# A change to a kernel

A Trainium2 kernel in raw Bass. Each change is traced through the code before it is run; then its result is given, and at the end why.

## The inputs

From the reference program:

~~~python
kernel_name = 'mk_recurrent_d1_jaxref_r8_9c4b99'
~~~

The reference program's inputs, by name, type and shape:

~~~text
L0_attn_u: float32 [2, 1024, 512]
L0_attn_Lambda_ri: float32 [64, 2]
L0_attn_p_ri: float32 [64, 2]
L0_attn_q_ri: float32 [64, 2]
L0_attn_Vc_ri: float32 [64, 64, 2]
L0_attn_Ct_ri: float32 [1, 64, 2]
L0_attn_Bp: float32 [64, 1]
L0_attn_D: float32 [1]
L0_attn_log_step: float32 [1]
L0_ffn_w1: float32 [1376, 512]
L0_ffn_w3: float32 [1376, 512]
L0_ffn_w2: float32 [512, 1376]
L0_ffn_lora_A1: float32 [16, 512]
L0_ffn_lora_B1: float32 [1376, 16]
L0_ffn_lora_A3: float32 [16, 512]
L0_ffn_lora_B3: float32 [1376, 16]
L0_ffn_lora_A2: float32 [16, 1376]
L0_ffn_lora_B2: float32 [512, 16]
~~~

## The kernel

This version passes the check below. Parts that the changes do not touch are left out, as marked.

~~~python
from contextlib import ExitStack
import numpy as np
import concourse.bass as bass
from concourse import mybir
ALU = mybir.AluOpType
ACT = mybir.ActivationFunctionType
F32 = mybir.dt.float32
F32R = mybir.dt.float32r
P = 128
D = 512
HID = 1376
R = 16
LORA_SCALE = 2.0
ROWS = 2048
NS = 64
BLK = 512
NBLK = ROWS // BLK
RT = BLK // P
DC = D // P
HT = (HID + P - 1) // P
EPS = 1e-5
COS, MASK, SIGN, MINUS_HALF, EULER, MINUS_ONE, EPSILON, EYE = 0, 4, 6, 7, 9, 10, 14, 16
MINUS_LOG_STEP, TWO_OVER_STEP, MINUS_RE, MINUS_IM = 0, 1, 2, 3
def hs(j):
    return min(P, HID - j * P)
PAIRED_FROM = 3
def group(t):
    if t < PAIRED_FROM:
        return t, hs(t)
    t0 = t - (t - PAIRED_FROM) % 2
    return t0, hs(t0) + hs(t0 + 1)
def group_end(t):
    return t if t < PAIRED_FROM else group(t)[0] + 1
def part_chunks(t):
    if t < PAIRED_FROM:
        return range(DC)
    h = t - group(t)[0]
    return range(h * DC // 2, (h + 1) * DC // 2)
def part_cols(t):
    return len(part_chunks(t)) * group(t)[1]
LINE = 256
def tile_units(t0):
    return -(-group(t0)[1] * 4 // LINE) * LINE // 4
JOINT = HT - 2
LAST = HID - (HT - 1) * P
APART = P // 2
SHARED = LAST - APART
JOINT_COLS = 2 * group(JOINT)[1]
JOINT_HI = {1: 0, 3: P + LAST}
JOINT_GATE, JOINT_LAST, JOINT_UP = (0, 2 * P + 2 * P), (P, 3 * P + 2 * P), (2 * P, 4 * P + 2 * P)
JOINT_APART = 3 * P
def up_units():
    tail = np.arange(JOINT * P, HID)
    return np.concatenate([np.arange(JOINT * P), tail[P + APART:], tail[:P], tail[P:P + APART]])
def w13_starts():
    at, top = {}, 0
    for t0 in sorted({group(t)[0] for t in range(HT)}):
        if t0 == JOINT:
            at[1, t0] = top
            top += DC * 2 * JOINT_COLS * 4
            continue
        for kind in (1, 3):
            at[kind, t0] = top
            top += 2 * DC * tile_units(t0) * 4
    return at, top
W13_AT, W13_BYTES = w13_starts()
PART_AT = [sum(part_cols(u) for u in range(t)) for t in range(HT)]
ST_COLS = 2 * D + HID
MV_COLS = 2 * HID + D
LORA_COLS = ST_COLS + MV_COLS
A_COL = {1: 0, 3: D, 2: 2 * D}
B_COL = {1: ST_COLS, 3: ST_COLS + HID, 2: ST_COLS + 2 * HID}
FIRST_COLS = {1: 2 * D, 3: 2 * D + 2 * P}
LORA_FIRST = 2 * D + 4 * P
LANES_ST, LANES_MV = ST_COLS * R // P, MV_COLS * R // P
STACK = ((1, 0), (0, 1), (0, 0))
STACK_STEP = P // R
FACTORS_BY_DVE = 832
PLAIN = {1: 1, 3: 1, 2: -1}
A_FIRST = {1: 0, 3: D}
FOLD_FIRST = [(1, 0), (3, 0), (1, 1), (3, 1)]
def folds(place, j):
    if j == 0 or j == HT - 1:
        return []
    if j == 1:
        return {"gate": [(2, 0), (1, 2)], "up": [(3, 2), (1, 3)], "down": [(2, 1)]}[place]
    if j == 2:
        return {"gate": [(1, 4)], "up": [(3, 3), (3, 4)], "down": [(2, 2)]}[place]
    if place == "down":
        return [(2, j)] if j < HT - 2 else [(2, HT - 2), (2, HT - 1)]
    return [(1 if place == "gate" else 3, j + 2)] if j < HT - 2 else []
FOLDS = FOLD_FIRST + [f for j in range(HT) for p in ("gate", "up", "down") for f in folds(p, j)]
FOLD_NO = {f: n for n, f in enumerate(FOLDS)}
POOL_LO = [(1, 3), (3, 3), (3, 4)]
DVE_LO = [f for f in FOLDS if f not in POOL_LO]
NORM_AT_FIRST = {(HT - 1, "up"): (0,), (HT - 1, "down"): (1,), "out": (2, 3)}
SPLIT_AT_FIRST = {(HT - 1, "down"): (0,), "out": (1, 2, 3)}
NORM_AT = {(5, "down"): (0,), (6, "down"): (1,), (7, "down"): (2,), (8, "down"): (3,), "out": ()}
SPLIT_AT = {(6, "down"): (0,), (7, "down"): (1,), (8, "down"): (2,), (9, "down"): (3,), "out": ()}
MOMENTS_AT_FIRST = {(4, "down"): (0,), (5, "down"): (1,), (6, "down"): (2, 3)}
MOMENTS_AT = {(r, "down"): (r,) for r in range(RT)}
RECIPROCAL_AT = [(2, "down"), (3, "down")]
KAPPA_AT, KROW_AT = (5, "gate"), (6, "down")
TOEPLITZ_AT = (9, "up")
def spare_uses():
    uses = [("fold", f) for f in FOLD_FIRST] + [("B",)]
    for j in range(HT):
        for place in ("gate", "up", "down"):
            uses += [("fold", f) for f in folds(place, j)]
            if (j, place) == KAPPA_AT:
                uses.append(("kappa",))
            if (j, place) == KROW_AT:
                uses.append(("krow",))
    return uses
def spare_table():
    table, count = {}, [0, 0]
    for n, use in enumerate(spare_uses()):
        table[use] = (n % 2, count[n % 2])
        count[n % 2] += 1
    for c in (0, 1):
        table["conv", 0, c] = (c, count[c])
    return table
SPARE = spare_table()
def spare(b, use, first):
    if first:
        return SPARE[use]
    bank, n = SPARE["conv", 0, use[2]]
    return bank, n + b
def s4_constants():
    L = D
# ... lines 131 to 139 left out
    powers = np.tile([-0.5, -0.5, np.e, -1.0, -1.0, -1.0, -1.0, EPS, EPS], (P, 1))
# ... lines 141 to 147 left out
def build(nc, x, xT, w1, w3, w2, lora, lora_st, lora_mv, s4_lanes, s4_vc, s4_bp, s4_scalars, trig, lanes, dft, outT):
    ctx = ExitStack()
    with ctx:
        base = (nc.sbuf_base + 63) // 64 * 64
        def at(name, shape, off, dt=F32):
            return nc.alloc_sbuf_tensor_at(name, shape, dt, offset=base + off)
        top = [0]
        def put(name, shape, dt=F32, line=32):
            off = (top[0] + line - 1) // line * line
            top[0] = off + int(np.prod(shape[1:])) * 4
            return at(name, shape, off, dt)
# ... lines 159 to 167 left out
        lst = put("lora_stack", [P, LORA_COLS], F32R)
# ... lines 169 to 190 left out
        lr = at("lora_first", [P, LORA_FIRST], W13_AT[1, 7])
        spread = at("lora_spread", [P, LANES_ST + LANES_MV], W13_AT[3, 3])
        spread_hl = at("lora_spread_split", [P, 2, LANES_ST + LANES_MV], W13_AT[1, 5], F32R)
        s4_tile = 5
        top[0] = w2f_off + s4_tile * 2 * D * 4
# ... lines 196 to 206 left out
        xres = at("xres", [P, half_res + DC * BLK], lora_off)
        gate = at("gate", [P, 2, BLK], lora_off + DC * BLK * 4)
        rows_next = at("rows_next", [P, 2, D], lora_off + (DC + 2) * BLK * 4)
        scale_rows = at("scale_rows", [P, 2, BLK], lora_off + (DC + 4) * BLK * 4)
# ... lines 211 to 213 left out
        k_dram = nc.dram_tensor("k_scratch", [P, P + D], F32, kind="Internal")
        scales_dram = nc.dram_tensor("scales_scratch", [2, BLK], F32, kind="Internal")
        def bank(name):
            return ctx.enter_context(nc.psum_tensor(name, [P, BLK], F32))
        h1, h3 = bank("h1"), bank("h3")
        sp = [bank("spare0"), bank("spare1")]
        f = [bank(f"f{i}") for i in range(DC)]
        conv = [sp[0], sp[1], h3, h1]
        OUT_ORDER, LAST_ORDER = (3, 2, 1, 0), (3, 0, 1, 2)
        HALVES = (slice(0, BLK // 2), slice(BLK // 2, BLK))
        last_halves = (conv[LAST_ORDER[3]], f[LAST_ORDER[0]])
        def sem(name):
            return ctx.enter_context(nc.semaphore(name))
        x_in = [sem(f"x_in{i}") for i in range(RT)]
        rows_in = [sem(f"rows_in{i}") for i in range(2)]
        raw_in = [sem(f"raw_in{i}") for i in range(6)]
        lora_in, const_in = sem("lora_in"), sem("const_in")
        spread_in, stack_in, stack_cleared = sem("spread_in"), sem("stack_in"), sem("stack_cleared")
        s4_in, trig_in, bvec_in, dft_in = sem("s4_in"), sem("trig_in"), sem("bvec_in"), sem("dft_in")
        res0_in, res_in = sem("res0_in"), sem("res_in")
        scale_rows_in, tz_in = sem("scale_rows_in"), sem("tz_in")
        out_done, scales_stored, k_stored = sem("out_done"), sem("scales_stored"), sem("k_stored")
        stats_done, stats_seen, moments_ready = sem("stats_done"), sem("stats_seen"), sem("moments_ready")
        eps_added, rstd_ready, shift_step, shift_ready = map(sem, ("eps_added", "rstd_ready", "shift_step", "shift_ready"))
        first_eps, first_rstd, first_shift = sem("first_eps"), sem("first_rstd"), sem("first_shift")
        half_set, factors_dve, factors_pool = sem("half_set"), sem("factors_dve"), sem("factors_pool")
        xn_ready, xt_turned = sem("xn_ready"), sem("xt_turned")
        scaled, normed = sem("scaled"), sem("normed")
        xhi_done, xlo_done = sem("xhi_done"), sem("xlo_done")
        fold_ready, fold_added, whi_done = sem("fold_ready"), sem("fold_added"), sem("whi_done")
        wlo_done, wlo_pool = sem("wlo_done"), sem("wlo_pool")
        spread_hi, spread_lo = sem("spread_hi"), sem("spread_lo")
        spare_free = [sem("spare_free0"), sem("spare_free1")]
        h1_ready, h3_ready, silu_done, g_done = map(sem, ("h1_ready", "h3_ready", "silu_done", "g_done"))
        ghi_done, glo_done, g_used = map(sem, ("ghi_done", "glo_done", "g_used"))
        shared_moved, apart_moved, ups_added = sem("shared_moved"), sem("apart_moved"), sem("ups_added")
        g_cleared, table_loaded = sem("g_cleared"), sem("table_loaded")
# ... lines 251 to 261 left out
        def joint_lows(j):
            c0, c1 = part_chunks(j)[0], part_chunks(j)[-1] + 1
            n = SHARED + P
            return [(joint[:, c0:c1, JOINT_LAST[1] + LAST:JOINT_LAST[1] + LAST + n], slice(0, n),
                     joint[:, c0:c1, JOINT_HI[3]:JOINT_HI[3] + n]),
                    (joint[:, c0:c1, JOINT_APART + APART:JOINT_APART + P], slice(n, n + APART),
                     joint[:, c0:c1, JOINT_APART:JOINT_APART + APART])]
        def w13_tile(kind, j, hl):
            t0 = group(j)[0]
            if t0 == JOINT:
                s = (JOINT_GATE if kind == 1 else JOINT_UP)[hl]
                return joint[:, :, s:s + P]
            n = DC * tile_units(t0)
            s = W13_AT[kind, t0] // 4 + hl * n
            u = (j - t0) * P
            return w13[:, s:s + n].rearrange("p (c u) -> p c u", c=DC)[:, :, u:u + P]
        def folded(kind, j, hl):
            if kind == 2:
                return w2f[0:hs(j), j, hl, :]
            t0, units = group(j)
            chunks = part_chunks(j)
            if t0 == JOINT:
                s = JOINT_HI[kind] if hl == 0 else JOINT_GATE[1]
                return joint[:, chunks[0]:chunks[-1] + 1, s:s + units]
            n = DC * tile_units(t0)
            s = W13_AT[kind, t0] // 4 + hl * n
            return w13[:, s:s + n].rearrange("p (c u) -> p c u", c=DC)[:, chunks[0]:chunks[-1] + 1, 0:units]
        def raw_slot(kind, j):
            return (kind - 1) * 2 + j % 2
        def raw_tile(kind, j):
            s = raw_slot(kind, j)
            if kind == 2:
                return raw[0:hs(j), s, :]
            return raw[:, s, 0:part_cols(j)].rearrange("p (c u) -> p c u", u=group(j)[1])
        def fold_cols(kind, j):
            return D if kind == 2 else part_cols(j)
        def wait_split(eng, kind, j):
            if (kind, j) in POOL_LO:
                eng.wait_ge(wlo_pool, POOL_LO.index((kind, j)) + 1)
            else:
                eng.wait_ge(wlo_done, DVE_LO.index((kind, j)) + 1)
        def resid(par, c):
            return xres[:, bass.ds(par * half_res + c * BLK, BLK)]
        def gate_last(n):
            return gate[:, n, :] if n < 2 else rows_next[:, n - 2, :]
        def row_tile(b, r):
            if isinstance(b, int) and b < 2:
                return (xn, rows_1)[b][:, r, :]
            return rows_next[:, r % 2, :]
        def wait_residual(eng, b):
            if isinstance(b, int) and b == 0:
                eng.wait_ge(res0_in, 16)
            else:
                eng.wait_ge(res_in, 16 * b)
        def wait_group(eng, kind, j):
            for t in range(group(j)[0], group_end(j) + 1):
                wait_split(eng, kind, t)
        block = ctx.enter_context(nc.Block())
        @block.sync
        def _(sync):
            def load_rows(b, pair):
                src = x[bass.ds(b * BLK, BLK), :].rearrange("(p r) d -> p r d", r=RT)[:, 2 * pair:2 * pair + 2, :]
                if isinstance(b, int) and b < 2:
                    dst = rows_1[:, 2 * pair:2 * pair + 2, :]
                else:
                    sync.wait_ge(stats_done, b * RT + 2 * pair)
                    dst = rows_next[:, :, :]
                sync.dma_start(dst, src).then_inc(rows_in[pair], 16)
            def store_scales(b):
                sync.wait_ge(shift_ready, b * (RT // 2))
                sync.dma_start(scales_dram[:, :].rearrange("k (p r) -> p k r", r=RT), scales[:, :, :]) \
                    .then_inc(scales_stored, 16)
            def spread_scales(b):
                sync.wait_ge(scales_stored, 16 * b)
                row = bass.AP(tensor=scales_dram, offset=0, ap=[[0, P], [BLK, 2], [1, BLK]])
                sync.dma_start(scale_rows[:, :, :], row).then_inc(scale_rows_in, 16)
            def load_raw(kind, j):
                if j >= 2:
                    wait_split(sync, kind, j - 2)
                if kind == 2:
                    src = w2[j * P:j * P + hs(j), :]
                else:
                    src = (w1 if kind == 1 else w3)[:, PART_AT[j]:PART_AT[j] + part_cols(j)]
                s = raw_slot(kind, j)
                dst = raw[0:hs(j), s, :] if kind == 2 else raw[:, s, 0:part_cols(j)]
                sync.dma_start(dst, src).then_inc(raw_in[s], 16)
            def load_residual(b, par):
                dst = xres[:, bass.ds(par * half_res, DC * BLK)].rearrange("p (c r) -> p c r", c=DC)
                src = xT[:, :, bass.ds(b * BLK, BLK)]
                sync.dma_start(dst, src).then_inc(res0_in if isinstance(b, int) and b == 0 else res_in, 16)
            def store(b, par):
                for n, c in enumerate(OUT_ORDER):
                    sync.wait_ge(res_done, b * DC + n + 1)
                    sync.dma_start(outT[c * P:(c + 1) * P, bass.ds(b * BLK, BLK)], resid(par, c)).then_inc(out_done, 16)
            def load_tile(r):
                sync.dma_start(xn[:, r, :], x[r * P:(r + 1) * P, :]).then_inc(x_in[r], 16)
            load_tile(0)
            sync.wait_ge(factors_dve, 1)
            sync.wait_ge(factors_pool, 1)
            sync.dma_start(lr[0:P:STACK_STEP, :], lora).then_inc(lora_in, 16)
            sync.dma_start(lane_c[:, :], lanes).then_inc(const_in, 16)
            load_raw(1, 0)
            load_tile(3)
            load_raw(3, 0)
            sync.dma_start(spread[:, 0:LANES_ST], lora_st).then_inc(spread_in, 16)
            sync.dma_start(spread[:, LANES_ST:LANES_ST + LANES_MV], lora_mv).then_inc(spread_in, 16)
            for kind, j in FOLD_FIRST[2:] + [(2, 0)]:
                load_raw(kind, j)
            sync.dma_start(lane_d[:, :], s4_lanes).then_inc(s4_in, 16)
            sync.dma_start(scal[:, :], s4_scalars.to_broadcast([P, 2])).then_inc(s4_in, 16)
            sync.dma_start(bp_sb[:, :], s4_bp).then_inc(bvec_in, 16)
            sync.dma_start(vc_sb[:, :], s4_vc).then_inc(bvec_in, 16)
            sync.wait_ge(spread_lo, 1)
            sync.wait_ge(stack_cleared, 2)
            for n, (st, mv) in enumerate(STACK):
                for hl, cols, lane_cols in ((st, slice(0, ST_COLS), slice(0, LANES_ST)),
                                            (mv, slice(ST_COLS, LORA_COLS), slice(LANES_ST, LANES_ST + LANES_MV))):
                    sync.dma_start(lst[n:P:STACK_STEP, cols].bitcast(F32).rearrange("r (k c) -> r k c", k=P // R),
                                   spread_hl[:, hl, lane_cols].bitcast(F32)).then_inc(stack_in, 16)
            early = [(1, 2), (3, 2), (1, 3), (2, 1), (3, 3)]
            for kind, j in early[:2]:
                load_raw(kind, j)
            sync.dma_start(trig_sb[:, :, :].rearrange("p a l -> p (a l)"), trig.to_broadcast([P, 2 * D])) \
                .then_inc(trig_in, 16)
            for kind, j in early[2:]:
                load_raw(kind, j)
            sync.dma_start(dft_sb[:, :, :], dft).then_inc(dft_in, 16)
            later = [f_ for f_ in FOLDS[len(FOLD_FIRST):] if f_ not in early + [(2, 0)]]
            for kind, j in later[:6]:
                load_raw(kind, j)
            load_rows(1, 0)
            load_rows(1, 1)
            sync.wait_ge(xt_turned, RT)
            load_residual(1, 1)
            for kind, j in later[6:]:
                load_raw(kind, j)
            store_scales(1)
            sync.wait_ge(fold_ready, len(FOLDS))
            spread_scales(1)
            load_residual(0, 0)
# ... lines 402 to 410 left out
            b, par = NBLK - 1, (NBLK - 1) % 2
            parts = [(c, slice(0, BLK)) for c in LAST_ORDER[:3]] + [(LAST_ORDER[3], cols) for cols in HALVES]
            for i, (c, cols) in enumerate(parts):
                sync.wait_ge(res_done, b * DC + i + 1)
                sync.dma_start(outT[c * P:(c + 1) * P, b * BLK + cols.start:b * BLK + cols.stop], resid(par, c)[:, cols]) \
                    .then_inc(out_done, 16)
            sync.wait_ge(out_done, (NBLK * DC + 1) * 16)
        @block.scalar
        def _(act):
            def fold_hi(kind, j):
                act.wait_ge(fold_added, FOLD_NO[kind, j] + 1)
                if (kind, j) == (1, rows_tile):
                    act.wait_ge(stats_done, 2 * RT)
                nc.scalar.copy(folded(kind, j, 0), raw_tile(kind, j)).then_inc(whi_done, 1)
            def rows_hi(r):
                act.wait_ge(xt_turned, r + 1)
                nc.scalar.copy(xt[:, 0, 0, :, r * P:(r + 1) * P],
                               f[r][:, :].rearrange("p (c u) -> p c u", c=DC)).then_inc(xhi_done, 1)
            def next_hi(b, c, par):
                act.wait_ge(normed, (b - 1) * DC + c + 1)
                nc.scalar.copy(xt[:, par, 0, c, :], xnt[:, par, 1, c, :]).then_inc(xhi_done, 1)
            def hidden(b, j):
                t = b * HT + j
                act.wait_ge(h1_ready, t + 1)
                if not (isinstance(b, int) and t == 0):
                    act.wait_ge(glo_done, t)
                if j == HT - 1:
                    nc.scalar.activation(g[0:LAST, :], h1[0:LAST, :], ACT.Silu).then_inc(silu_done, 1)
                    if not isinstance(b, int) or b > 0:
                        act.wait_ge(g_done, b * HT)
                    nc.scalar.copy(ups[APART:LAST, :], h1[LAST:P, :]).then_inc(shared_moved, 1)
                    return
                nc.scalar.activation(g[:, :], h1[:, :], ACT.Silu).then_inc(silu_done, 1)
            def move_apart(b):
                act.wait_ge(h3_ready, b * HT + HT)
                nc.scalar.copy(ups[0:APART, :], h3[APART:P, :]).then_inc(apart_moved, 1)
            def hidden_hi(b, j):
                t = b * HT + j
                if j == HT - 1:
                    move_apart(b)
                act.wait_ge(g_done, t + 1)
                if j > 0:
                    act.wait_ge(g_used, b * (HT - 1) + j)
                elif not isinstance(b, int) or b > 0:
                    act.wait_ge(f_ready, b * DC)
                nc.scalar.copy(ghl[:, 0, :], g[:, :]).then_inc(ghi_done, 1)
            def rows_norm(r):
                act.wait_ge(first_shift, r + 1)
                nc.scalar.activation(xn[:, r, :], xn[:, r, :], ACT.Identity, bias=scales[:, 1, r:r + 1],
                                     scale=scales[:, 0, r:r + 1]).then_inc(xn_ready, 1)
            def last_gate(b):
                act.wait_ge(res_done, b * DC)
                for n, c in enumerate(LAST_ORDER):
                    act.wait_ge(f_ready, b * DC + n + 1)
                    nc.scalar.activation(gate_last(n), f[c][:, :], ACT.Silu).then_inc(gate_done, 1)
            def out_gate(b):
                for n, c in enumerate(OUT_ORDER):
                    e = b * DC + n
                    act.wait_ge(f_ready, e + 1)
                    if n >= 2 or not isinstance(b, int) or b > 0:
                        act.wait_ge(res_done, e - 1)
                    nc.scalar.activation(gate[:, n % 2, :], f[c][:, :], ACT.Silu).then_inc(gate_done, 1)
            def body(b, par_next, first, last):
                norm_at = NORM_AT_FIRST if first else NORM_AT
                for j in range(HT):
                    for place in ("gate", "up", "down"):
# ... lines 477 to 497 left out
                        if first and (j, place) == KROW_AT:
# ... lines 499 to 503 left out
                            act.sem_inc(spare_free[SPARE[("krow",)][0]], 1)
                        if first and (j, place) == TOEPLITZ_AT:
                            act.wait_ge(tz_in, 16)
                            nc.scalar.copy(tzs[:, 0, :], tz[:, :]).then_inc(tz_hi, 1)
# ... lines 508 to 516 left out
            nc.scalar.activation(g[:, P:P + 1], g[:, 0:1], ACT.Silu).then_inc(table_loaded, 1)
            nc.scalar.copy(lst[:, ST_COLS:LORA_COLS], g[:, 0:1].to_broadcast([P, MV_COLS])).then_inc(stack_cleared, 1)
            rows_norm(0)
            rows_norm(1)
            fold_hi(1, 0)
            rows_hi(0)
            act.wait_ge(spread_in, 32)
            nc.scalar.copy(spread_hl[:, 0, :], spread[:, :]).then_inc(spread_hi, 1)
            rows_norm(2)
            rows_hi(1)
# ... lines 527 to 529 left out
            rows_hi(3)
            fold_hi(1, 1)
            fold_hi(3, 1)
            hidden(0, 0)
            act.wait_ge(b_ready, 1)
            nc.scalar.copy(bvec[:, :], sp[SPARE[("B",)][0]][:, 0:2]).then_inc(b_copied, 1)
            act.wait_ge(b_copied, 1)
            act.sem_inc(spare_free[SPARE[("B",)][0]], 1)
            body(0, 1, True, False)
            with act.Fori(1, NBLK - 1) as b:
                body(b, (b + 1) % 2, False, False)
            body(NBLK - 1, None, False, True)
        @block.vector
        def _(dve):
            def fold_add(kind, j):
                n = FOLD_NO[kind, j]
                bk = SPARE["fold", (kind, j)][0]
                dve.wait_ge(raw_in[raw_slot(kind, j)], 16 * (j // 2 + 1))
                dve.wait_ge(fold_ready, n + 1)
                rt = raw_tile(kind, j)
                low = sp[bk][0:rt.shape[0], 0:fold_cols(kind, j)]
                if kind != 2:
                    low = low.rearrange("p (c u) -> p c u", u=group(j)[1])
                nc.vector.scalar_tensor_tensor(out=rt, in0=low,
                                               scalar=LORA_SCALE, in1=rt, op0=ALU.mult, op1=ALU.add) \
                    .then_inc(fold_added, 1)
                dve.wait_ge(fold_added, n + 1)
                dve.sem_inc(spare_free[bk], 1)
            def fold_lo(kind, j):
                if (kind, j) in POOL_LO:
                    return
                dve.wait_ge(whi_done, FOLD_NO[kind, j] + 1)
                if kind == 3 and j >= JOINT:
                    for part, (low, units, high) in enumerate(joint_lows(j)):
                        ins = nc.vector.tensor_tensor(low, raw_tile(kind, j)[:, :, units], high.bitcast(F32), ALU.subtract)
                    ins.then_inc(wlo_done, 1)
                    return
                nc.vector.tensor_tensor(folded(kind, j, 1), raw_tile(kind, j), folded(kind, j, 0).bitcast(F32),
                                        ALU.subtract).then_inc(wlo_done, 1)
            def rows_moments(b, r):
                i = b * RT + r
                if isinstance(b, int) and b == 0:
                    dve.wait_ge(x_in[r], 16)
                else:
                    dve.wait_ge(rows_in[r // 2], 16 * b)
                nc.vector.bn_stats(stats[:, r % 2, :], row_tile(b, r)).then_inc(stats_done, 1)
                dve.wait_ge(stats_done, i + 1)
                dve.sem_inc(stats_seen, 1)
                nc.vector.bn_aggr(moments[:, r, :], stats[:, r % 2, :]).then_inc(moments_ready, 1)
            def rows_first(r):
                rows_moments(0, r)
                dve.wait_ge(moments_ready, r + 1)
                nc.vector.tensor_scalar(scales[:, 0, r:r + 1], moments[:, r, 1:2], EPS, None, ALU.add).then_inc(first_eps, 1)
            def rows_lo(r):
                dve.wait_ge(xhi_done, r + 1)
                nc.vector.tensor_tensor(xt[:, 0, 1, :, r * P:(r + 1) * P],
                                        f[r][:, :].rearrange("p (c u) -> p c u", c=DC),
                                        xt[:, 0, 0, :, r * P:(r + 1) * P].bitcast(F32),
                                        ALU.subtract).then_inc(xlo_done, 1)
            def next_shift(b, c, par):
                dve.wait_ge(scaled, (b - 1) * DC + c + 1)
                part = xnt[:, par, 1, c, :]
                nc.vector.tensor_tensor(part, part, scale_rows[:, 1, :], ALU.add).then_inc(normed, 1)
            def next_lo(b, c, par):
                dve.wait_ge(xhi_done, b * DC + c + 1)
                nc.vector.tensor_tensor(xt[:, par, 1, c, :], xnt[:, par, 1, c, :],
                                        xt[:, par, 0, c, :].bitcast(F32), ALU.subtract).then_inc(xlo_done, 1)
            def hidden_mul(b, j):
                t = b * HT + j
                dve.wait_ge(silu_done, t + 1)
                dve.wait_ge(h3_ready, t + 1)
                if j == HT - 1:
                    dve.wait_ge(shared_moved, b + 1)
                    dve.wait_ge(apart_moved, b + 1)
                    nc.vector.tensor_tensor(ups[0:APART, :], ups[0:APART, :], h3[0:APART, :], ALU.add).then_inc(ups_added, 1)
                    dve.wait_ge(ups_added, b + 1)
                    nc.vector.tensor_tensor(g[0:LAST, :], g[0:LAST, :], ups[:, :], ALU.mult).then_inc(g_done, 1)
                    return
                nc.vector.tensor_tensor(g[:, :], g[:, :], h3[:, :], ALU.mult).then_inc(g_done, 1)
            def hidden_lo(b, j):
                t = b * HT + j
                dve.wait_ge(ghi_done, t + 1)
                nc.vector.tensor_tensor(ghl[:, 1, :], g[:, :], ghl[:, 0, :].bitcast(F32),
                                        ALU.subtract).then_inc(glo_done, 1)
            def last_sum(b, par):
                steps = [(n, conv[c], slice(0, BLK)) for n, c in enumerate(LAST_ORDER[:3])]
                steps += [(3, out, cols) for out, cols in zip(last_halves, HALVES)]
                wait_residual(dve, b)
                for i, (n, out, cols) in enumerate(steps):
                    part = gate_last(n)[:, cols]
                    dve.wait_ge(gate_done, b * DC + n + 1)
                    dve.wait_ge(conv_ready, b * DC + i + 1)
                    nc.vector.tensor_tensor(part, part, out[:, cols], ALU.mult).then_inc(conv_used, 1)
                    dve.wait_ge(conv_used, b * DC + i + 1)
                    sum_ = resid(par, LAST_ORDER[n])[:, cols]
                    nc.vector.tensor_tensor(sum_, sum_, part, ALU.add).then_inc(res_done, 1)
            def out_sum(b, par):
                for n, c in enumerate(OUT_ORDER):
# ... lines 628 to 687 left out
            dve.wait_ge(spread_hi, 1)
            nc.vector.tensor_tensor(spread_hl[:, 1, :], spread[:, :], spread_hl[:, 0, :].bitcast(F32), ALU.subtract) \
                .then_inc(spread_lo, 1)
            rows_lo(1)
            fold_lo(3, 0)
            rows_lo(2)
            rows_lo(3)
            fold_add(1, 1)
            fold_add(3, 1)
            fold_lo(1, 1)
            fold_lo(3, 1)
            hidden_mul(0, 0)
            body(0, 0, 1, True, False)
            with dve.Fori(1, NBLK - 1) as b:
                body(b, b % 2, (b + 1) % 2, False, False)
            body(NBLK - 1, (NBLK - 1) % 2, None, False, True)
        @block.tensor
        def _(pe):
            def take(b, use, first):
                bk, n = spare(b, use, first)
                if not isinstance(n, int) or n > 0:
                    pe.wait_ge(spare_free[bk], n)
                return sp[bk]
            def fold(kind, j):
                bankt = take(0, ("fold", (kind, j)), True)
                plain = j <= PLAIN[kind]
                a, bc = (A_FIRST[kind], FIRST_COLS[kind]) if plain else (A_COL[kind], B_COL[kind])
                fac = lr if plain else lst
                if (kind, j) == FOLDS[len(FOLD_FIRST)]:
                    pe.wait_ge(stack_in, 2 * len(STACK) * 16)
                if kind == 2:
                    mm = pe.matmul(bankt[0:hs(j), :], fac[:, a + j * P:a + j * P + hs(j)], fac[:, bc:bc + D],
                                   start=True, stop=True)
                else:
                    t0, units = group(j)
                    for n, c in enumerate(part_chunks(j)):
                        mm = pe.matmul(bankt[:, n * units:(n + 1) * units], fac[:, a + c * P:a + (c + 1) * P],
                                       fac[:, bc + t0 * P:bc + t0 * P + units], start=True, stop=True)
                mm.then_inc(fold_ready, 1)
            def turn_rows(r):
                pe.wait_ge(xn_ready, r + 1)
                for c in range(DC):
                    mm = pe.transpose(f[r][:, c * P:(c + 1) * P], xn[:, r, c * P:(c + 1) * P], lane_c[:, EYE:EYE + P])
                mm.then_inc(xt_turned, 1)
            def three(out, w, m, start, stop):
                pe.matmul(out, w[1], m[0], start=start, stop=False)
                pe.matmul(out, w[0], m[1], start=False, stop=False)
                return pe.matmul(out, w[0], m[0], start=False, stop=stop)
            def hidden(b, par, j, kind, out, rows=slice(0, BLK)):
                for c in range(DC):
                    if j == 0 and kind == 1 and not (isinstance(b, int) and b == 0):
                        pe.wait_ge(xlo_done, b * DC + c + 1)
                    mm = three(out[:, rows], [w13_tile(kind, j, hl)[:, c, :] for hl in (0, 1)],
                               [xt[:, par, hl, c, rows] for hl in (0, 1)], c == 0, c == DC - 1)
                return mm
            def hidden_last(b, par):
                for c in range(DC):
                    mm = three(h1[:, :], [joint[:, c, s:s + P] for s in JOINT_LAST],
                               [xt[:, par, hl, c, :] for hl in (0, 1)], c == 0, c == DC - 1)
                mm.then_inc(h1_ready, 1)
            def hidden_apart(b, par):
                for c in range(DC):
                    for hl in (1, 0):
                        mm = pe.matmul(h3[:, :], joint[:, c, JOINT_APART:JOINT_APART + P], xt[:, par, hl, c, :],
                                       start=(c == 0 and hl == 1), stop=(c == DC - 1 and hl == 0))
                mm.then_inc(h3_ready, 1)
            def keep_busy(n):
                for _ in range(n):
                    pe.matmul(h1[:, 0:P], g[:, 0:P], g[:, 0:P], start=True, stop=True)
            def start():
                lo, hi = slice(0, BLK // 2), slice(BLK // 2, BLK)
                pe.wait_ge(g_cleared, 1)
                keep_busy(11)
                pe.wait_ge(lora_in, 16)
                fold(1, 0)
                fold(3, 0)
                pe.wait_ge(const_in, 16)
                turn_rows(0)
                fold(1, 1)
                turn_rows(1)
                fold(3, 1)
                turn_rows(2)
                pe.wait_ge(whi_done, 1)
# ... lines 771 to 782 left out
                hidden(0, 0, 0, 1, h1, hi).then_inc(h1_ready, 1)
                bankt = take(0, ("B",), True)
                pe.wait_ge(bvec_in, 32)
                pe.matmul(bankt[:, 0:2], vc_sb[:, :], bp_sb[:, :], start=True, stop=True).then_inc(b_ready, 1)
                hidden(0, 0, 0, 3, h3, hi).then_inc(h3_ready, 1)
            def down_wait(b, j):
                t = b * HT + j
                pe.wait_ge(ghi_done, t + 1)
                pe.wait_ge(glo_done, t + 1)
                if j == 0 and (not isinstance(b, int) or b > 0):
                    pe.wait_ge(gate_done, b * DC)
            def down_chunk(j, c):
                return three(f[c][:, :], [w2f[:, j, hl, c * P:(c + 1) * P] for hl in (0, 1)],
                             [ghl[:, hl, :] for hl in (0, 1)], j == 0, j == HT - 1)
            def down(b, j):
                down_wait(b, j)
                for c in range(DC):
                    mm = down_chunk(j, c)
                mm.then_inc(g_used, 1)
            def convolve(b, par, c_out, first):
                t = b * HT + HT
                if c_out < 2:
                    out = take(b, ("conv", b, c_out), first)
                else:
                    if c_out == 3:
                        pe.wait_ge(shared_moved, b + 1)
                    pe.wait_ge((g_done, silu_done)[c_out - 2], t)
                    out = conv[c_out]
                for c in range(c_out + 1):
                    k = (c_out - c) * P
                    mm = three(out[:, :], [tzs[:, hl, k:k + P] for hl in (0, 1)],
                               [xt[:, par, hl, c, :] for hl in (0, 1)], c == 0, c == c_out)
                mm.then_inc(conv_ready, 1)
            def convolve_halves(b, par, c_out):
                pe.wait_ge(g_done, b * HT + HT)
                pe.wait_ge(gate_done, b * DC + 1)
                for out, cols in zip(last_halves, HALVES):
                    for c in range(c_out + 1):
                        s = (c_out - c) * P
                        mm = three(out[:, cols], [tzs[:, hl, s:s + P] for hl in (0, 1)],
                                   [xt[:, par, hl, c, cols] for hl in (0, 1)], c == 0, c == c_out)
                    mm.then_inc(conv_ready, 1)
            def extras(j, place):
                for kind, t in folds(place, j):
                    fold(kind, t)
                if (j, place) == KAPPA_AT:
                    bankt = take(0, ("kappa",), True)
                    pe.wait_ge(res_ready, 2)
                    pe.wait_ge(v_ready, 1)
                    for c in range(4):
                        mm = pe.matmul(bankt[:, 8 * c:8 * c + 8], res[:, c * P:(c + 1) * P], vmat[:, :],
                                       start=True, stop=True)
                    mm.then_inc(kappa_ready, 1)
                if (j, place) == KROW_AT:
                    bankt = take(0, ("krow",), True)
                    pe.wait_ge(dft_in, 16)
                    pe.wait_ge(coef_ready, 2)
                    for c in range(4):
                        half = slice(c // 2 * (D // 2), (c // 2 + 1) * (D // 2))
                        mm = pe.matmul(bankt[:, half], coef[:, c:c + 1].to_broadcast([P, P]), dft_sb[:, c, :],
                                       start=(c % 2 == 0), stop=(c % 2 == 1))
                    mm.then_inc(krow_ready, 1)
            def body(b, par, first, last):
                if first:
                    start()
                for j in range(1 if first else 0, HT):
# ... lines 849 to 859 left out
                    if first:
                        extras(j, "gate")
                    if first:
                        wait_group(pe, 3, j)
# ... lines 864 to 871 left out
                    if first:
                        extras(j, "up")
                    if j > 0:
                        if first:
# ... lines 876 to 905 left out
        def _(pool):
            steps = [0]
            def then(ins):
                steps[0] += 1
                ins.then_inc(s4_step, 1)
                pool.wait_ge(s4_step, steps[0])
            def ts(out, a, scalar, op):
                return nc.gpsimd.tensor_scalar(out, a, scalar, None, op)
            def tt(out, a, c, op):
                return nc.gpsimd.tensor_tensor(out, a, c, op)
            def rows_rstd(b, r):
                two, n = slice(r, r + 2), (b - 1) * (RT // 2) + r // 2 + 1
                pool.wait_ge(moments_ready, b * RT + r + 2)
                tt(scales[:, 0, two], moments[:, two, 1], lane_c[:, EPSILON:EPSILON + 2], ALU.add).then_inc(eps_added, 1)
                pool.wait_ge(eps_added, n)
                tt(scales[:, 0, two], scales[:, 0, two], lane_c[:, MINUS_HALF:MINUS_HALF + 2], ALU.pow) \
                    .then_inc(rstd_ready, 1)
                pool.wait_ge(rstd_ready, n)
                tt(scales[:, 1, two], moments[:, two, 0], scales[:, 0, two], ALU.mult).then_inc(shift_step, 1)
                pool.wait_ge(shift_step, n)
                tt(scales[:, 1, two], scales[:, 1, two], lane_c[:, MINUS_ONE:MINUS_ONE + 2], ALU.mult) \
                    .then_inc(shift_ready, 1)
            def next_scale(b, par):
                pool.wait_ge(scale_rows_in, 16 * b)
                pool.wait_ge(res_in, 16 * b)
                for c in range(DC):
                    tt(xnt[:, par, 1, c, :], resid(par, c), scale_rows[:, 0, :], ALU.mult).then_inc(scaled, 1)
# ... lines 933 to 935 left out
            pool.wait_ge(factors_pool, 1)
            nc.gpsimd.memset(lst[:, 0:ST_COLS].bitcast(F32), 0.0).then_inc(stack_cleared, 1)
            nc.gpsimd.memset(half[:, :], -0.5).then_inc(half_set, 1)
            pool.wait_ge(half_set, 1)
            for r in range(RT):
                pool.wait_ge(first_eps, r + 1)
                tt(scales[:, 0, r:r + 1], scales[:, 0, r:r + 1], half[:, :], ALU.pow).then_inc(first_rstd, 1)
                pool.wait_ge(first_rstd, r + 1)
                nc.gpsimd.tensor_scalar(scales[:, 1, r:r + 1], moments[:, r, 0:1], scales[:, 0, r:r + 1], -1.0,
                                        ALU.mult, ALU.mult).then_inc(first_shift, 1)
                pool.wait_ge(first_shift, r + 1)
            pool.wait_ge(const_in, 16)
            def fold_lo(kind, j):
                pool.wait_ge(whi_done, FOLD_NO[kind, j] + 1)
                tt(folded(kind, j, 1), raw_tile(kind, j), folded(kind, j, 0).bitcast(F32), ALU.subtract) \
                    .then_inc(wlo_pool, 1)
                pool.wait_ge(wlo_pool, POOL_LO.index((kind, j)) + 1)
            pool.wait_ge(s4_in, 16 * 2)
            then(ts(small[:, MINUS_LOG_STEP:MINUS_LOG_STEP + 1], scal[:, 1:2], -1.0, ALU.mult))
            then(tt(small[:, TWO_OVER_STEP:TWO_OVER_STEP + 1], lane_c[:, EULER:EULER + 1],
                    small[:, MINUS_LOG_STEP:MINUS_LOG_STEP + 1], ALU.pow))
            then(ts(small[:, TWO_OVER_STEP:TWO_OVER_STEP + 1], small[:, TWO_OVER_STEP:TWO_OVER_STEP + 1], 2.0, ALU.mult))
            then(ts(small[:, MINUS_RE:MINUS_IM + 1], lane_d[:, 0:2], -1.0, ALU.mult))
            pool.sem_inc(small_ready, 1)
            pool.wait_ge(den_ready, 3)
            then(tt(den_im[:, :], den_im[:, :], res[:, :], ALU.add))
            then(tt(mag[:, :], den_re[:, :], den_re[:, :], ALU.mult))
            then(tt(res[:, :], den_im[:, :], den_im[:, :], ALU.mult))
            tt(mag[:, :], mag[:, :], res[:, :], ALU.add).then_inc(mag_ready, 1)
            for kind, j in POOL_LO:
                fold_lo(kind, j)
            then(ts(vtmp[:, 0:1], lane_d[:, 3:4], lane_c[:, SIGN:SIGN + 1], ALU.mult))
            then(ts(vtmp[:, 1:2], lane_d[:, 5:6], lane_c[:, SIGN:SIGN + 1], ALU.mult))
            pool.wait_ge(b_copied, 1)
            v = vmat[:, :].rearrange("p (k r) -> p k r", r=2)
            for ui, (ua, ub) in enumerate([(lane_d[:, 4:5], vtmp[:, 1:2]), (lane_d[:, 2:3], vtmp[:, 0:1])]):
                for wi, (wre, wim) in enumerate([(bvec[:, 0:1], bvec[:, 1:2]), (lane_d[:, 6:7], lane_d[:, 7:8])]):
                    k = 2 * ui + wi
                    then(tt(vtmp[:, 4:5], ua, wre, ALU.mult))
                    then(tt(vtmp[:, 5:6], ub, wim, ALU.mult))
                    then(tt(v[:, k, 0:1], vtmp[:, 4:5], vtmp[:, 5:6], ALU.add))
                    then(tt(vtmp[:, 6:7], ua, wim, ALU.mult))
                    then(tt(vtmp[:, 7:8], ub, wre, ALU.mult))
                    then(tt(v[:, k, 1:2], vtmp[:, 6:7], vtmp[:, 7:8], ALU.subtract))
            ts(vmat[:, :], vmat[:, :], lane_c[:, SIGN:SIGN + 1], ALU.mult).then_inc(v_ready, 1)
            pool.wait_ge(v_ready, 1)
            pool.wait_ge(inv_ready, len(RECIPROCAL_AT))
            tt(res[0:NS, :], den_re[0:NS, :], mag[0:NS, :], ALU.mult).then_inc(res_ready, 1)
            pool.wait_ge(res_ready, 1)
# ... lines 985 to 989 left out
            q = [cplx[:, i, :] for i in range(12)]
            def cmul(re, im, a, c, t0, t1):
                then(tt(t0, a[0], c[0], ALU.mult))
                then(tt(t1, a[1], c[1], ALU.mult))
                then(tt(re, t0, t1, ALU.subtract))
                then(tt(t0, a[0], c[1], ALU.mult))
                then(tt(t1, a[1], c[0], ALU.mult))
                then(tt(im, t0, t1, ALU.add))
            cmul(q[2], q[3], k01, k10, q[0], q[1])
            then(tt(q[2], q[2], cosl, ALU.mult))
            then(tt(q[3], q[3], cosl, ALU.mult))
            then(tt(q[4], k11[0], cosl, ALU.mult))
            then(ts(q[4], q[4], 1.0, ALU.add))
            then(tt(q[5], k11[1], cosl, ALU.mult))
            then(tt(q[6], q[4], q[4], ALU.mult))
            then(tt(q[7], q[5], q[5], ALU.mult))
            then(tt(q[6], q[6], q[7], ALU.add))
            then(tt(q[6], q[6], lane_c[:, MINUS_ONE:MINUS_ONE + 4], ALU.pow))
            then(tt(q[4], q[4], q[6], ALU.mult))
# ... lines 1009 to 1016 left out
            tt(coef[:, 0:2], q[8][:, 0:2], q[0][:, 0:2], ALU.subtract).then_inc(coef_ready, 1)
            tt(coef[:, 2:4], q[1][:, 0:2], q[9][:, 2:4], ALU.add).then_inc(coef_ready, 1)
            then(nc.gpsimd.memset(krow[:, 0:P], 0.0))
            pool.wait_ge(krow_copied, 1)
            then(tt(krow[:, P:P + D // 2], even_odd[:, 0, :], even_odd[:, 1, :], ALU.add))
            then(tt(krow[:, P + D - 1:P + D // 2 - 1:-1], even_odd[:, 0, :], even_odd[:, 1, :], ALU.subtract))
            tt(krow[:, P:P + 1], krow[:, P:P + 1], scal[:, 0:1], ALU.add).then_inc(krow_done, 1)
            pool.wait_ge(krow_done, 1)
            pool.dma_start(k_dram[:, :], krow[:, :]).then_inc(k_stored, 16)
# ... lines 1026 to 1034 left out
            pool.wait_ge(shift_ready, RT // 2)
            nc.gpsimd.memset(w2f[hs(HT - 1):P, HT - 1, :, :].bitcast(F32), 0.0).then_inc(pads_cleared, 1)
            pool.wait_ge(pads_cleared, 1)
            pool.wait_ge(wlo_done, len(DVE_LO))
            next_scale(1, 1)
            with pool.Fori(1, NBLK - 1) as b:
# ... lines 1041 to 1044 left out
def kernel(L0_attn_u, L0_attn_Lambda_ri, L0_attn_p_ri, L0_attn_q_ri, L0_attn_Vc_ri, L0_attn_Ct_ri, L0_attn_Bp,
# ... lines 1046 to 1052 left out
    def turned_tiles(w):
        wt = _np.asarray(w).T.reshape(DC, P, HID)
        parts = [wt[part_chunks(t)[0]:part_chunks(t)[-1] + 1, :, group(t)[0] * P:group(t)[0] * P + group(t)[1]]
                 for t in range(HT)]
        return _np.concatenate([p_.transpose(1, 0, 2).reshape(P, -1) for p_ in parts], axis=1)
# ... lines 1058 to 1072 left out
    up = up_units()
# ... lines 1074 to 1087 left out
    args = [nc.dram_tensor(f"{k}_dram", a.shape, _mybir.dt.from_np(a.dtype), kind="ExternalInput").ap()
            for k, a in arrays.items()]
    args.append(nc.dram_tensor("outT_dram", (D, ROWS), F32, kind="ExternalOutput").ap())
# ... lines 1091 to 1094 left out
~~~

## The check

Each version is built for the chip and then run in the instruction-level simulator with its race detector on. The run must end, and the outputs must be finite and agree with the reference within bounds. A version can fail by a data race, a semaphore race, a deadlock, NaN or inf, wrong values, a read of memory that it has not written, or a refusal by the build. The simulator fills memory that was never written with NaN and refuses most reads of bytes that still belong to an earlier tile.

## Change 1, to the kernel above

~~~diff
--- before.py
+++ after.py
@@ -716,8 +716,10 @@
                 if (kind, j) == FOLDS[len(FOLD_FIRST)]:
                     pe.wait_ge(stack_in, 2 * len(STACK) * 16)
                 if kind == 2:
-                    mm = pe.matmul(bankt[0:hs(j), :], fac[:, a + j * P:a + j * P + hs(j)], fac[:, bc:bc + D],
-                                   start=True, stop=True)
+                    for h in (0, 1):
+                        z = slice(64 * h, 64 * h + 64)
+                        mm = pe.matmul(bankt[0:hs(j), :], fac[z, a + j * P:a + j * P + hs(j)], fac[z, bc:bc + D],
+                                   start=(h == 0), stop=(h == 1))
                 else:
                     t0, units = group(j)
                     for n, c in enumerate(part_chunks(j)):
~~~

### Trace

1. The diff has one hunk, in `fold` on the tensor engine, in the `kind == 2` branch. One matmul over all 128 rows of `fac` becomes two over `z = slice(64 * h, 64 * h + 64)`, with `start=(h == 0)` and `stop=(h == 1)`. Both write `bankt[0:hs(j), :]`, a spare PSUM bank. The semaphores `fold_ready`, `spare_free` and `stack_in` keep their lines.

2. Which buffer is `fac`? `PLAIN` gives -1 for kind 2, so `j <= PLAIN[kind]` is false for every j. Then `fac = lst`, in F32R, with `a = A_COL[2] = 1024` and `bc = B_COL[2]`. `ST_COLS = 1024 + 1376 = 2400`, so `bc = 2400 + 2752 = 5152`. `MV_COLS = 2752 + 512 = 3264`, so `LORA_COLS = 5664`, and `bc + D = 5664` ends exactly at the tile's edge.
   For j = 0 the stationary columns are 1024..1151. For j = 5 they are 1664..1791. For j = 10, `hs(10) = 1376 - 1280 = 96` gives 2304..2399. All lie inside `ST_COLS`.

3. Are both halves written before the read? The pool clears `lst[:, 0:ST_COLS]`, and the scalar engine fills `lst[:, ST_COLS:LORA_COLS]`, each incrementing `stack_cleared`. Sync waits for 2 before the six stack DMAs. The first of the later folds is `folds("gate", 1)[0] = (2, 0)`, which is `FOLDS[4]`. It waits `pe.wait_ge(stack_in, 2 * len(STACK) * 16)`, which is 96, equal to six DMAs of 16. All later kind-2 folds follow it on the same engine, so both partition halves are written.

4. Is the sum still the same? `lst[n:P:STACK_STEP, ...]` puts rank r at partition 8r + n, so ranks 0..7 lie in partitions 0..63 and ranks 8..15 in 64..127. The contraction adds all rows, so the two partial sums add to the old value up to rounding. The first matmul clears and overwrites over the written quadrants, and the second accumulates. For j = 10 the output is 96 partitions, three whole quadrants, and nothing beyond them is read. In program order the arithmetic holds.

5. Are operands legal? Starts at 0 and 64 are row-tile positions, stationary and moving agree in their partitions, and the output is 512 fp32 columns, one bank. Nothing printed forbids this.

6. Do the semaphore counts hold? `mm` is the h = 1 matmul, so `fold_ready` rises once per fold. For (2, 0), `fold_add` waits `fold_ready` at 5, as before. `spare_free` is still incremented once by the vector engine. The counts match, and no other engine opens the bank early, provided that the two matmuls complete in order.

7. May the two matmuls be in the bank together? The first takes rows 0..63, the second rows 64..127, so they occupy different row groups of the array. The Trainium skill on TensorE says that packed matmuls in distinct row groups run concurrently, starting about 4 ns apart, although each starts and ends in program order. That order is therefore not exclusion: 512 columns take hundreds of nanoseconds, and the second begins far inside the first.

8. Does anything separate them? The lines between are none: the loop body has only `pe.matmul`, and neither half waits on a semaphore incremented by the other. Both write `bankt[0:hs(j), :]`, for (2, 0) all 128 partitions and all 512 columns of `SPARE["fold", (2, 0)]`. That is use 5 after four folds and `("B",)`, so bank 5 % 2 = 1, `spare1`.
   The Trainium skill on PSUM says that different row tiles cannot access the same bank at once, that software must synchronise them, and that such a pair in one bank × quadrant raises a collision from 4 fp32 columns up. Here there are 512. The accumulation flag does not order them.

9. Is this an existing pattern? `three` and the other fold matmuls use `fac[:, ...]` or full tiles, one row span throughout, so queue order serves them there. The widths of a few operands such as `vc_sb` are declared in lines left out. That gives the new pair no cover either way.

10. The pair recurs for each of the eleven kind-2 folds, and the first met is (2, 0) at place "gate" of j = 1. Values, counts, bounds and initialised bytes closed. What stays open is two unordered row-tile writes into the same bytes of one bank. The chief doubt is whether the race detector models row tiles; if it takes tensor queue order as enough, the numbers would agree. The forecast is a data race in PSUM.

Verdict before the run: it fails with a data race (chance of passing: 24 in 100).

### Result

The version failed with a data race.

~~~text
PsumBankConflict: PSUM bank conflict (core 0): PE WRITE(spare1) and the earlier PE WRITE(spare1) both use PSUM bank 3, partitions 0-31, and nothing orders them: the earlier instruction is PE instruction #105 and engine PE is only synchronized with PE instructions through #79. PSUM collision: two Tensor Engine matmuls from different row tiles (stationary operands at SBUF partitions 0 and 64, tiling mode 64x128) write the same PSUM bank quadrant (partitions 0-127 and 0-127) without ordering. The PE array runs different row tiles of one tiling mode concurrently; on trn2 this is NRT error 1004 (PSUM_COLLISION) at 4 or more fp32 columns per matmul and silently wrong sums at 1-2 columns.
Prior Instruction I-1657 :  PE Matmult wait:S[stack_in]>=96 out=[dt.float32@spare1_set:[[512, 128], [1, 512]]] in=[dt.float32r@lora_stack_55_set+5152:[[5664, 64], [1, 512]], dt.float32r@lora_stack_55_set+1024:[[5664, 64], [1, 128]]] start_tensor_calc=True stop_tensor_calc=False tile_size=(64, 128) tile_position=(0, 0) 
Current Instruction I-1658 :  PE Matmult out=[dt.float32@spare1_set:[[512, 128], [1, 512]]] in=[dt.float32r@lora_stack_55_set+367648:[[5664, 64], [1, 512]], dt.float32r@lora_stack_55_set+363520:[[5664, 64], [1, 128]]] start_tensor_calc=False stop_tensor_calc=True tile_size=(64, 128) tile_position=(64, 0)  update:S[fold_ready]++1
~~~

## Trying a fix

Steps 7 and 8 found it: the I-1657 and I-1658 writes to `spare1`, from row tiles at partitions 0 and 64, have nothing between them. A repair can make `h == 1` wait on a semaphore that the `h == 0` matmul increments on completion, in every kind-2 fold.

~~~diff
--- before.py
+++ after.py
@@ -249,4 +249,5 @@
         shared_moved, apart_moved, ups_added = sem("shared_moved"), sem("apart_moved"), sem("ups_added")
         g_cleared, table_loaded = sem("g_cleared"), sem("table_loaded")
+        fold_half_done = sem("fold_half_done")
         conv_ready, f_ready, gate_done, conv_used, res_done = map(
             sem, ("conv_ready", "f_ready", "gate_done", "conv_used", "res_done"))
@@ -720,5 +721,8 @@
                         z = slice(64 * h, 64 * h + 64)
                         mm = pe.matmul(bankt[0:hs(j), :], fac[z, a + j * P:a + j * P + hs(j)], fac[z, bc:bc + D],
-                                   start=(h == 0), stop=(h == 1))
+                                       start=(h == 0), stop=(h == 1))
+                        if h == 0:
+                            mm.then_inc(fold_half_done, 1)
+                            pe.wait_ge(fold_half_done, j + 1)
                 else:
                     t0, units = group(j)
~~~

The wait holds the second row tile until the first has left the bank, so the collision closes. `folds` gives the kind-2 folds in the order j = 0 to 10, each once, so the count `j + 1` is exact and cannot deadlock. `fold_ready` still rises once per fold, from the second half. Left are the one extra semaphore, rounding of the split sum, and a possible second conflict with neighbouring full-array matmuls; the last is unlikely, because reuse waits for `spare_free`. Chance of passing: 90 in 100.

The patched version passed the check.

The run confirms that `fold_half_done` orders the two halves and that no other fault shows; the patched version was not run on a chip. The patch cures the fault: in each of the eleven kind-2 folds the second half waits for the first to complete. It keeps the split and the shared bank, but gives up the overlap of the two row tiles. No other printed fold splits its rows, so none needs mending.

## Why change 1 failed

The deciding rule comes from the message and the Trainium skill's page on PSUM: different row tiles of one tiling mode run concurrently and may not write one bank × quadrant unsynchronised. Queue order is no exclusion, and `start`/`stop` only steer accumulation. Before the change, `fac[:, ...]` gave each kind-2 fold one matmul over one row span. The fault is one that a chip would meet, as error 1004, since each half writes far more than 4 fp32 columns.

The trace in hindsight. Steps 7 and 8 decided it and hold. Step 6 made its count depend on the two matmuls completing in order; completion order alone does not keep them out of the bank together. Step 10's doubt, whether the race detector models row tiles, is settled by the tile sizes and positions in the message. The pass of the patched version agrees with steps 2 to 6: bounds, initialised bytes, the split sum and the counts brought no second fault. Step 9 mentioned declarations left out, such as that of `vc_sb`, and rightly rested nothing on them.

To carry over. When matmuls sit at different row tiles of one tiling mode, as when a contraction is split by partition, check that their outputs share no PSUM bank × quadrant or that a wait or an explicit drain separates the writes; an accumulation flag and queue order do not.
